# A change to a kernel

A Trainium2 kernel in raw Bass. Each change is traced through the code before it is run; then its result is given, and at the end why.

## The inputs

From the reference program:

~~~python
kernel_name = 'mk_gnn_resnorm_d1_gnn_r8_9aa351'
~~~

The reference program's inputs, by name, type and shape:

~~~text
x: float32 [4096, 512]
src: int32 [131072]
dst: int32 [131072]
edge_attr_8: float32 [131072, 8]
L0_gnn_Wq: float32 [512, 512]
L0_gnn_bq: float32 [512]
L0_gnn_Wk: float32 [512, 512]
L0_gnn_bk: float32 [512]
L0_gnn_Wv: float32 [512, 512]
L0_gnn_bv: float32 [512]
L0_gnn_Wo: float32 [512, 512]
L0_gnn_bo: float32 [512]
L0_gnn_ln1_g: float32 [512]
L0_gnn_ln1_b: float32 [512]
L0_gnn_ln2_g: float32 [512]
L0_gnn_ln2_b: float32 [512]
L0_gnn_W1: float32 [512, 1024]
L0_gnn_b1: float32 [1024]
L0_gnn_W2: float32 [1024, 512]
L0_gnn_b2: float32 [512]
~~~

## The kernel

This version passes the check below. Parts that the changes do not touch are left out, as marked.

~~~python
from contextlib import ExitStack
import concourse.bass as bass
from concourse import mybir
F32 = mybir.dt.float32
BF16 = mybir.dt.bfloat16
I32 = mybir.dt.int32
ALU = mybir.AluOpType
ACT = mybir.ActivationFunctionType
AX = mybir.AxisListType
P = 128
HEADS = 8
GROUP = 8
SUB = GROUP // 2
STREAMS = 8
# ... lines 15 to 20 stand in the diff
RESET_AT = 400
NO_COL = 1 << 20
def layer_kernel(nc, x, src, dst, edge_bias, Wq, bq, Wk, bk, Wv, bv, Wo, bo, ln1_g, ln1_b,
                 ln2_g, ln2_b, W1, b1, W2, b2, out):
    L, C = x.shape
    E = src.shape[0]
    HID = W1.shape[1]
    D = C // HEADS
    NT = L // P
    KT = C // P
    HT = HID // P
    HI = L // LO
    COLS = E // P
    STEPS = COLS // STREAMS
    SPI = STEPS // NT
# ... lines 36 to 45 stand in the diff
    records = nc.dram_tensor("records", [NBLK * GROUP, REC], F32, kind="Internal").ap()
    row_info = nc.dram_tensor("row_info", [L, 4], F32, kind="Internal").ap()
    row_key = nc.dram_tensor("row_key", [L], F32, kind="Internal").ap()
    rows_ranked = nc.dram_tensor("rows_ranked", [L, 4], F32, kind="Internal").ap()
    n_groups = nc.dram_tensor("n_groups", [1, NT], I32, kind="Internal").ap()
    qx = nc.dram_tensor("qx", [L, 2 * C], F32, kind="Internal").ap()
    kv = nc.dram_tensor("kv", [L, 2 * C], F32, kind="Internal").ap()
    blocks = records.rearrange("(n g) r -> n (g r)", g=GROUP)
    with ExitStack() as ctx:
        def sb(name, shape, dt=F32):
            return ctx.enter_context(nc.sbuf_tensor(name, shape, dt))
        def sem(name):
            return ctx.enter_context(nc.semaphore(name))
        region_a = sb("region_a", [P, 2 * GROUP * 2 * C])
        KV = [region_a[:, h * GROUP * 2 * C:(h + 1) * GROUP * 2 * C].rearrange("p (s c) -> p s c", s=GROUP)
# ... lines 61 to 65 left out
        x_in = region_a[:, COLS * (HEADS + 6):COLS * (HEADS + 6) + C]
        region_b = sb("region_b", [P, KT * C + KT * HID + HT * C])
        Wqkv = region_b[:, 0:3 * KT * C].rearrange("p (w k n) -> p w k n", w=3, k=KT)
        keys_all = region_b[:, 3 * KT * C:3 * KT * C + L]
# ... lines 70 to 76 stand in the diff
            pos_c[0] += words
            return v
        srcb = [part(STREAMS * P) for _ in range(2)]
        hib = [part(STREAMS * P)[0:HI, :] for _ in range(2)]
# ... lines 81 to 83 left out
        table_sb = part(STREAMS * LO)[0:HI, :]
        qx_row, kv_row = part(2 * C), part(2 * C)
        z1, zT1 = part(C), part(C)
# ... lines 87 to 99 stand in the diff
        lo_oh = [sb(f"lo_oh{i}", [P, STREAMS, LO], BF16) for i in range(2)]
        rank_w = sb("rank_w", [P, STREAMS])
# ... lines 102 to 104 left out
        iota_f = sb("iota_f", [P, P])
        part_i = sb("part_i", [P, 1], I32)
        part_f = sb("part_f", [P, 1])
        ident = sb("ident", [P, P])
# ... lines 109 to 116 stand in the diff
        hist = sb("hist", [HI, STREAMS, LO])
        start_tab = sb("start_tab", [HI, STREAMS, LO])
# ... lines 119 to 142 left out
        b1_half = sb("b1_half", [P, HT])
        stats = sb("stats", [P, 6])
# ... lines 145 to 151 stand in the diff
        rec = [sb(f"rec{i}", [P, GROUP, REC]) for i in range(2)]
        sc = [sb(f"sc{i}", [P, GROUP + 1, HEADS]) for i in range(2)]
        pr = [sb(f"pr{i}", [P, GROUP + 1, HEADS]) for i in range(2)]
        m_run = sb("m_run", [P, HEADS])
        m_new = sb("m_new", [P, HEADS])
        l_run = sb("l_run", [P, HEADS])
        l_sum = sb("l_sum", [P, HEADS])
        l_inv = sb("l_inv", [P, HEADS])
        bank = [ctx.enter_context(nc.psum_tensor(f"bank{i}", [P, 512], F32)) for i in range(8)]
        count_ps = bank[0][0:HI, :]
# ... lines 162 to 168 stand in the diff
        names = """kv00 kv01 kv10 kv11 rec_loaded src_loaded edges_loaded weights_loaded consts_a pad_ready
            table_cleared keys_ready turned turned_sb turned_out onehots_free onehots_ready hist_done prefix_in
# ... lines 171 to 205 stand in the diff
            with eng.Else():
                tile(0)
        @block.sync
        def _(sp):
# ... lines 210 to 249 left out
            with sp.Fori(0, NT) as it:
# ... lines 251 to 263 left out
                sp.sem_inc(S["sp_held"], 1)
                sp.dma_start(qx[bass.ts(it, P), 0:C], qx_row[:, 0:C]).then_inc(S["qkv_out"], 16)
                sp.dma_start(kv[bass.ts(it, P), :], kv_row).then_inc(S["qkv_out"], 16)
            sp.wait_ge(S["x_out"], 16 * NT)
            sp.wait_ge(S["phase1_pe"], 1)
            sp.wait_ge(S["phase1_dve"], 1)
            sp.dma_start(Wo_sb, Wo.rearrange("(k p) n -> p k n", p=P)).then_inc(S["weights2"], 16)
            sp.dma_start(W1_sb, W1.rearrange("(k p) n -> p k n", p=P)).then_inc(S["weights2"], 16)
            sp.dma_start(W2_sb, W2.rearrange("(k p) n -> p k n", p=P)).then_inc(S["weights2"], 16)
# ... lines 273 to 279 stand in the diff
                sp.wait_ge(S["row_used"], t)
                sp.dma_start(row_w[:, :], rows_ranked[bass.ts(t, P), :]).then_inc(S["row_loaded"], 16)
        @block.gpsimd
        def _(pool):
            def hold(semaphore, value):
                pool.wait_ge(semaphore, value)
                pool.sem_inc(S["pool_held"], 1)
            pool.iota(iota_i[:, :], pattern=[[1, P]], base=0, channel_multiplier=0).then_inc(S["consts_a"], 1)
            pool.iota(part_i[:, :], pattern=[[0, 1]], base=0, channel_multiplier=1).then_inc(S["consts_a"], 1)
            pool.iota(rid_i[:, :], pattern=[[1, LO]], base=0, channel_multiplier=LO).then_inc(S["consts_a"], 1)
            pool.memset(pad_rec[:, :, 0:HEADS], PAD_BIAS).then_inc(S["pad_ready"], 1)
            pool.memset(pad_rec[:, :, HEADS:HEADS + 1].bitcast(I32), NO_COL).then_inc(S["pad_ready"], 1)
# ... lines 292 to 310 left out
            pool.wait_ge(S["qkv_out"], 32 * NT)
            pool.wait_ge(S["x_out"], 16 * NT)
# ... lines 313 to 315 left out
            groups = pool.alloc_register("pool_groups")
            n_rec = pool.alloc_register("pool_recs")
            n_idx = pool.alloc_register("pool_idx")
# ... lines 319 to 349 stand in the diff
                    hold(S["rec_loaded"], pool.snap(n_rec) * 16)
                    hold(S["quiet"], pool.snap(n_resets))
                    pool.drain()
                    pool.dma_reset(range(DMA_COUNTS[0].num, DMA_COUNTS[-1].num + 1))
                    pool.sem_clear(range(DMA_COUNTS[0].num, DMA_COUNTS[-1].num + 1))
                    pool.reg_mov(n_rec, 0)
                    pool.reg_mov(since, 0)
# ... lines 357 to 384 stand in the diff
                pool.wait_ge(S["out_ready"], i + 1)
                pool.indirect_dma_start(out, bass.IndirectOffsetOnAxis(ap=out_idx[:, 0:1], axis=0),
                                        out_w, None).then_inc(S["out_sent"], 16)
            hold(S["rec_loaded"], pool.snap(n_rec) * 16)
            pool.wait_ge(S["out_sent"], 16 * NT)
        @block.scalar
        def _(act):
            for i, to in enumerate((qx_row, kv_row)):
                for b0 in range(0, TB, 4):
                    w = min(4, TB - b0) * P
                    act.wait_ge(S["turned"], i * ((TB + 3) // 4) + b0 // 4 + 1)
                    last = act.copy(to[:, b0 * P:b0 * P + w], bank[2 * i + b0 // 4][:, 0:w])
# ... lines 397 to 401 left out
            with act.Fori(0, NT) as it:
# ... lines 403 to 420 left out
                for c in range(KT):
                    last = act.activation(zT1[:, c * P:(c + 1) * P], turn_ps[:, c * P:(c + 1) * P], ACT.Identity,
                                          bias=ln1_cols[:, 1, c:c + 1], scale=ln1_cols[:, 0, c:c + 1])
# ... lines 424 to 428 left out
                for w, to in enumerate((qx_row[:, 0:C], kv_row[:, 0:C], kv_row[:, C:2 * C])):
                    act.wait_ge(S["qkv_done"], it * 3 + w + 1)
                    act.activation(to, qkv_ps[w][:, :], ACT.Copy, scale=SCALE if w == 0 else 1.0).then_inc(S["qkv_sb"], 1)
            act.drain()
            act.mul(b1_half[:, :], b1_col[:, :], 0.5).then_inc(S["phase1_act"], 1)
            act.drain()
            act.wait_ge(S["ng_out"], 16)
# ... lines 436 to 442 stand in the diff
                act.wait_ge(S["scT_ready"], n + 1)
                act.copy(scT_sb, scT_ps).then_inc(S["scT_sb_ready"], 1)
# ... lines 445 to 476 stand in the diff
                                          bias=ln2_cols[:, 1, c:c + 1], scale=ln2_cols[:, 0, c:c + 1])
                last.then_inc(S["z2_sb"], 1)
            def hidden(k):
                act.wait_ge(S["h_done"], k)
                for c in range(HT):
                    ps = h_ps[c // 4][:, (c % 4) * P:(c % 4 + 1) * P]
# ... lines 483 to 518 stand in the diff
                dve.wait_ge(semaphore, value)
                dve.sem_inc(S["dve_held"], 1)
# ... lines 521 to 524 left out
            dve.memset(zeros_bf[:, :], 0.0)
            dve.memset(ones[:, :], 1.0)
# ... lines 527 to 537 stand in the diff
            dve.wait_ge(S["src_loaded"], 16)
            dve.tensor_copy(src_f, int_a)
            dve.tensor_scalar(int_b, int_a, LO.bit_length() - 1, None, ALU.arith_shift_right)
# ... lines 541 to 649 left out
            def reset():
                with dve.If(dve.snap(loads[0]) > RESET_AT):
                    dve.reg_add(n_resets, n_resets, 1)
                    dve.drain().then_inc(S["quiet"], 1)
                    hold(S["restarted"], dve.snap(n_resets))
                    for r in loads:
                        dve.reg_mov(r, 0)
            def heads(ap):
                return ap.rearrange("p (h d) -> p h d", h=HEADS)
            def products(h):
                n = dve.snap(n_prods)
                loaded = dve.snap(loads[h]) * (16 * SUB) + 16 * SUB
# ... lines 662 to 670 stand in the diff
                n = dve.snap(n_acc)
# ... lines 672 to 736 stand in the diff
                dve.drain()
# ... lines 738 to 766 stand in the diff
            for i, of in enumerate((src_f, hi_f)):
                for b in range(TB):
                    last = pe.transpose(bank[2 * i + b // 4][:, (b % 4) * P:(b % 4 + 1) * P], of[:, b * P:(b + 1) * P], ident[:, :])
                    if b % 4 == 3 or b == TB - 1:
                        last.then_inc(S["turned"], 1)
            pe.wait_ge(S["turned_sb"], 2)
            pe.matmul(count_ps, zeros_bf[:, 0:HI], zeros_bf[:, :], start=True, stop=True)
            pe.sem_inc(S["onehots_free"], 2)
            pe.sem_inc(S["srcb_used"], 2)
            def count(b):
                for s in range(STREAMS):
                    last = pe.matmul(count_ps[:, s * LO:(s + 1) * LO], hi_oh[b][:, s, :], lo_oh[b][:, s, :],
# ... lines 779 to 825 left out
            pe.wait_ge(S["qkv_done"], 3 * NT)
            pe.sem_inc(S["phase1_pe"], 1)
            pe.wait_ge(S["qkv_sb"], 3 * NT)
            pe.wait_ge(S["sel_free"], STEPS + 1)
            pe.wait_ge(S["weights2"], 48)
            pe.wait_ge(S["ng_out"], 16)
            groups = pe.alloc_register("pe_groups")
            n_scT = pe.alloc_register("pe_scT")
# ... lines 834 to 854 stand in the diff
                pe.wait_ge(S["vT_sb_ready"], n + 1)
                pe.wait_ge(S["acc_taken"], n)
                for c in range(KT):
# ... lines 858 to 884 stand in the diff
                pe.matmul(wo_ps[:, :], ident[:, :], x_w, start=False, stop=False)
                pe.wait_ge(S["att_sb"], k)
# ... lines 887 to 897 stand in the diff
                        last = pe.matmul(h_ps[m // 4][:, (m % 4) * P:(m % 4 + 1) * P], W1_sb[:, c, m * P:(m + 1) * P],
                                         z2T[:, c * P:(c + 1) * P], start=c == 0, stop=c == KT - 1)
                last.then_inc(S["h_done"], 1)
            def down(k):
                pe.wait_ge(S["s_ready"], k)
                pe.matmul(y_ps[:, :], ones[:, :], bias2[:, C:2 * C], start=True, stop=False)
                pe.matmul(y_ps[:, :], ident[:, :], s_w, start=False, stop=False)
                pe.wait_ge(S["h_ready"], k)
                for m in range(HT):
                    last = pe.matmul(y_ps[:, :], hT[:, m * P:(m + 1) * P], W2_sb[:, m, :], start=False, stop=m == HT - 1)
# ... lines 908 to 927 stand in the diff
    "Wq", "bq", "Wk", "bk", "Wv", "bv", "Wo", "bo", "ln1_g", "ln1_b", "ln2_g", "ln2_b", "W1", "b1", "W2", "b2")]
def kernel(**inputs):
# ... lines 930 to 944 left out
~~~

## The check

Each version is built for the chip and then run in the instruction-level simulator with its race detector on. The run must end, and the outputs must be finite and agree with the reference within bounds. A version can fail by a data race, a semaphore race, a deadlock, NaN or inf, wrong values, a read of memory that it has not written, or a refusal by the build. The simulator fills memory that was never written with NaN and refuses most reads of bytes that still belong to an earlier tile.

## Change 1, to the kernel above

~~~diff
--- before.py
+++ after.py
@@ -15,6 +15,8 @@
 REC = 12
 LO = 64
 EPS = 1e-5
+PAIRS = GROUP // 2
+PEEL = 5
 PAD_BIAS = -3.0e38
 FLOOR = -1.0e38
 TINY = 1.0e-30
@@ -36,10 +38,11 @@
     TB = COLS // P
     RPP = L // P
     NBLK = E // GROUP + 2 * L
-    SH = GROUP * HEADS
+    SH = SUB * HEADS
+    FOLD = P // SH
     PADN = 96
     SCALE = float(D) ** -0.5
-    assert 2 * SH == P
+    assert FOLD == 4 and D % FOLD == 0 and NT > 1
     assert SPI % 2 == 0 and SPI * NT == STEPS and (NBLK * GROUP) % (P * PADN) == 0
     srcT = nc.dram_tensor("srcT", [COLS, P], F32, kind="Internal").ap()
     hiT = nc.dram_tensor("hiT", [COLS, P], F32, kind="Internal").ap()
@@ -70,7 +73,7 @@
         Wo_sb = region_b[:, 0:KT * C].rearrange("p (k n) -> p k n", k=KT)
         W1_sb = region_b[:, KT * C:KT * C + KT * HID].rearrange("p (k n) -> p k n", k=KT)
         W2_sb = region_b[:, KT * C + KT * HID:].rearrange("p (k n) -> p k n", k=HT)
-        region_c = sb("region_c", [P, 13440])
+        region_c = sb("region_c", [P, 13568])
         pos_c = [0]
         def part(words):
             v = region_c[:, pos_c[0]:pos_c[0] + words]
@@ -87,13 +90,13 @@
         greater = part(L // 2).bitcast(BF16)
         used_sort = pos_c[0]
         pos_c[0] = 0
-        q_w, x_w, stage = part(C), part(C), part(2 * C)
+        q_w, x_w, row_qx = part(C), part(C), part(2 * C)
         acc, att, attT = part(C), part(C), part(C)
         s_w, z2, z2T, out_w = part(C), part(C), part(C), part(C)
         th, hb, hT = part(HID), part(HID), part(HID)
         prods = part(GROUP * C).rearrange("p (s c) -> p s c", s=GROUP)
-        scT_sb, vT_sb = part(P), part(C)
-        assert max(used_sort, pos_c[0]) <= 13440
+        scT_sb, vT_sb = part(2 * P), part(C)
+        assert max(used_sort, pos_c[0]) <= 13568
         pad_rec = sb("pad_rec", [P, PADN, REC])
         rec_w = [sb(f"rec_w{i}", [P, STREAMS, REC]) for i in range(2)]
         hi_oh = [sb(f"hi_oh{i}", [P, STREAMS, HI], BF16) for i in range(2)]
@@ -109,8 +112,8 @@
         tri = sb("tri", [P, P])
         triT = sb("triT", [P, P])
         fold = sb("fold", [P, SH])
-        part_half = sb("part_half", [P, 1])
-        half_i = sb("half_i", [P, 1], I32)
+        quarter_f = sb("quarter_f", [P, 1])
+        quarter_i = sb("quarter_i", [P, 1], I32)
         ones = sb("ones", [1, P])
         zeros_bf = sb("zeros_bf", [P, STREAMS * LO], BF16)
         eps_t = sb("eps_t", [P, 1])
@@ -145,7 +148,7 @@
         mv = sb("mv", [P, 2])
         std = sb("std", [P, 1])
         rstd = sb("rstd", [P, 1])
-        perm = sb("perm", [P, NT + 1])
+        perm = sb("perm", [P, NT + 2])
         row_w = sb("row_w", [P, 4])
         idx = [sb(f"idx{i}", [P, 1], I32) for i in range(2)]
         out_idx = sb("out_idx", [P, 1], I32)
@@ -162,7 +165,7 @@
         sel_ps = [bank[1], bank[6]]
         turn_ps = bank[2]
         qkv_ps = bank[3:6]
-        scT_ps, sc_ps = bank[0][:, 0:P], bank[4][:, 0:SH]
+        scT_ps, sc_ps = bank[0][:, 0:2 * P], bank[4][:, 0:2 * SH]
         vT_ps, acc_ps = bank[1], bank[7]
         wo_ps = y_ps = bank[3]
         h_ps = bank[5:7]
@@ -171,35 +174,34 @@
             prefix_out info_ready info_out keys_loaded srcb0 srcb1 srcb_used hit_ready g_done sel_free oh1_ready
             counted1 table_ready pos_ready rec_ready scat0 scat1 x_loaded stats1 std1 z1_ready z1_turned z1_sb x_out
             qkv_done qkv_sb qkv_out rank_ready ranked ranked_loaded ng_ready ng_out phase1_dve phase1_act
-            phase1_pe weights2 row_loaded row_used stage_loaded q_ready x_ready idx_set bias_used prods_ready scT_ready
-            scT_sb_ready sc_summed sc_ready p_ready v_dve v_act y_taken summed0 summed1 vT_sb_ready acc_ready acc_taken
+            phase1_pe weights2 row_loaded row_used qx_loaded x_ready idx_set bias_used prods_ready scT_ready
+            scT_sb_ready sc_summed sc_ready p_ready v_dve v_act y_taken summed vT_sb_ready acc_ready acc_taken
             att_ready att_turned
             att_sb wo_done z2_ready z2_turned z2_sb h_done h_act h_ready y_done out_ready out_sent consts_c
-            q_used s_ready quiet restarted pool_held dve_held sp_held stats_end stats_mid std_end std_mid""".split()
+            s_ready quiet restarted pool_held dve_held sp_held stats_end stats_mid std_end std_mid""".split()
         S = {n: sem(n) for n in names}
         SRCB = [S["srcb0"], S["srcb1"]]
         SCAT = [S["scat0"], S["scat1"]]
         DMA_COUNTS = [S[n] for n in ("kv00", "kv01", "kv10", "kv11", "rec_loaded")]
         KVS = [[S["kv00"], S["kv01"]], [S["kv10"], S["kv11"]]]
-        SUMMED = [S["summed0"], S["summed1"]]
         block = ctx.enter_context(nc.Block())
         def load_count(eng, t):
             return eng.value_load(n_groups[0:1, bass.ds(t, 1)], min_val=1, max_val=NBLK)
-        def tile_groups(eng, n, f, body, between=None, after=None, reset=None):
-            body(f, first=True, more=n > 1, at_reset=False)
-            if between:
-                between()
-            with eng.If(n > 1):
-                body(1 - f, first=False, more=n > 2, at_reset=True)
-            if after:
-                after()
-            with eng.If(n > 2):
-                with eng.Fori(1, (n + 1) // 2) as i:
+        def tile_groups(eng, n, f, body, alone, reset=None):
+            body(f, 0)
+            for g in range(1, PEEL):
+                with eng.If(n > g):
+                    body((f + g) % 2, g)
+                with eng.Else():
+                    alone(g)
+            assert PEEL % 2
+            with eng.If(n > PEEL):
+                with eng.Fori(PEEL // 2, n // 2) as i:
                     if reset:
                         reset()
-                    body(f, first=False, more=n > i * 2 + 1, at_reset=False)
-                    with eng.If(n > i * 2 + 1):
-                        body(1 - f, first=False, more=n > i * 2 + 2, at_reset=True)
+                    body(1 - f, PEEL)
+                    with eng.If(n > i * 2 + 2):
+                        body(f, PEEL)
         def by_half(eng, groups, tile):
             with eng.If(eng.snap(groups) % 2 > 0):
                 tile(1)
@@ -273,7 +275,7 @@
             sp.wait_ge(S["ranked"], 16 * RPP)
             sp.dma_start(ranked_sb[:, :, :], rows_ranked.rearrange("(t p) w -> t p w", p=P)).then_inc(S["ranked_loaded"], 16)
             with nc.allow_non_contiguous_dma(reason="one word a row"):
-                sp.dma_start(perm[:, 1:], rows_ranked[:, 0:1].rearrange("(t p) w -> p (t w)", p=P)).then_inc(S["ranked_loaded"], 16)
+                sp.dma_start(perm[:, 2:], rows_ranked[:, 0:1].rearrange("(t p) w -> p (t w)", p=P)).then_inc(S["ranked_loaded"], 16)
                 sp.wait_ge(S["ng_ready"], 1)
                 sp.dma_start(n_groups.rearrange("a t -> t a"), ng_i[:, :]).then_inc(S["ng_out"], 16)
             with sp.Fori(0, NT) as t:
@@ -319,31 +321,42 @@
             n_out = pool.alloc_register("pool_outs")
             since = pool.alloc_register("pool_since")
             n_resets = pool.alloc_register("pool_resets")
-            for r in (groups, n_rec, n_idx, n_out, since, n_resets):
+            n_tiles = pool.alloc_register("pool_tiles")
+            for r in (n_tiles, groups, n_rec, n_idx, n_out, since, n_resets):
                 pool.reg_mov(r, 0)
             def load_records(h):
                 pool.reg_add(n_rec, n_rec, 1)
                 pool.indirect_dma_start(rec[h][:, :, :].rearrange("p s r -> p (s r)"), None, blocks,
                                         bass.IndirectOffsetOnAxis(ap=idx[h][:, 0:1], axis=0)).then_inc(S["rec_loaded"], 16)
-            def body(h, first, more, at_reset):
+            def send():
+                with pool.If(pool.snap(n_tiles) > 2):
+                    hold(S["out_ready"], pool.snap(n_out) + 1)
+                    pool.reg_add(n_out, n_out, 1)
+                    pool.indirect_dma_start(out, bass.IndirectOffsetOnAxis(ap=out_idx[:, 0:1], axis=0),
+                                            out_w, None).then_inc(S["out_sent"], 16)
+            def body(h, stage):
                 g = pool.snap(groups)
                 k = pool.snap(n_idx)
                 hold(S["rec_loaded"], pool.snap(n_rec) * 16)
-                for a in range(2):
-                    hold(SUMMED[a], g)
-                    for s in range(a * SUB, (a + 1) * SUB):
-                        pool.indirect_dma_start(KV[h][:, s, :], None, kv,
-                                                bass.IndirectOffsetOnAxis(ap=rec[h][:, s, HEADS:HEADS + 1].bitcast(I32), axis=0),
-                                                bounds_check=L - 1, oob_is_err=False).then_inc(KVS[h][a], 16)
+                for s in range(GROUP):
+                    if s % 2 == 0:
+                        hold(S["summed"], g * PAIRS + s // 2 + 1)
+                    pool.indirect_dma_start(KV[h][:, s, :], None, kv,
+                                            bass.IndirectOffsetOnAxis(ap=rec[h][:, s, HEADS:HEADS + 1].bitcast(I32), axis=0),
+                                            bounds_check=L - 1, oob_is_err=False).then_inc(KVS[h][s // SUB], 16)
                 pool.reg_add(groups, groups, 1)
                 if h == 0:
                     pool.reg_add(since, since, 1)
-                with pool.If(more):
-                    pool.tensor_scalar(idx[1 - h][:, :], idx[h][:, :], 1.0, row_w[:, 2:3], ALU.add, ALU.min).then_inc(S["idx_set"], 1)
-                    pool.reg_add(n_idx, n_idx, 1)
-                    hold(S["idx_set"], k + 1)
-                    hold(S["bias_used"], g + 1)
-                    load_records(1 - h)
+                pool.tensor_scalar(idx[1 - h][:, :], idx[h][:, :], 1.0, row_w[:, 2:3], ALU.add, ALU.min).then_inc(S["idx_set"], 1)
+                pool.reg_add(n_idx, n_idx, 1)
+                hold(S["idx_set"], k + 1)
+                hold(S["bias_used"], g + 1)
+                load_records(1 - h)
+                if stage == PEEL - 2:
+                    send()
+            def alone(stage):
+                if stage == PEEL - 2:
+                    send()
             def reset():
                 with pool.If(pool.snap(since) > RESET_AT):
                     pool.reg_add(n_resets, n_resets, 1)
@@ -357,28 +370,24 @@
                     pool.drain().then_inc(S["restarted"], 1)
             with pool.Fori(0, NT) as t:
                 n = load_count(pool, t)
+                pool.reg_add(n_tiles, n_tiles, 1)
                 hold(S["row_loaded"], t * 16 + 16)
                 hold(S["x_ready"], t)
-                pool.indirect_dma_start(stage, None, qx,
-                                        bass.IndirectOffsetOnAxis(ap=row_w[:, 0:1].bitcast(I32), axis=0)).then_inc(S["stage_loaded"], 16)
+                pool.indirect_dma_start(row_qx, None, qx,
+                                        bass.IndirectOffsetOnAxis(ap=row_w[:, 0:1].bitcast(I32), axis=0)).then_inc(S["qx_loaded"], 16)
                 def first_records(f):
                     k = pool.snap(n_idx)
+                    hold(S["rec_loaded"], pool.snap(n_rec) * 16)
                     pool.tensor_copy(idx[f][:, :], row_w[:, 1:2].bitcast(I32)).then_inc(S["idx_set"], 1)
                     pool.reg_add(n_idx, n_idx, 1)
                     hold(S["idx_set"], k + 1)
                     hold(S["bias_used"], pool.snap(groups))
                     load_records(f)
-                def send():
-                    with pool.If(t > 1):
-                        hold(S["out_ready"], pool.snap(n_out) + 1)
-                        pool.reg_add(n_out, n_out, 1)
-                        pool.indirect_dma_start(out, bass.IndirectOffsetOnAxis(ap=out_idx[:, 0:1], axis=0),
-                                                out_w, None).then_inc(S["out_sent"], 16)
                 def tile(f):
                     first_records(f)
-                    tile_groups(pool, n, f, body, between=send, reset=reset)
+                    tile_groups(pool, n, f, body, alone, reset)
                 by_half(pool, groups, tile)
-                hold(S["stage_loaded"], t * 16 + 16)
+                hold(S["qx_loaded"], t * 16 + 16)
                 hold(S["idx_set"], pool.snap(n_idx))
                 pool.engine_nop().then_inc(S["row_used"], 1)
             for i in range(max(NT - 2, 0), NT):
@@ -436,7 +445,8 @@
             groups = act.alloc_register("act_groups")
             n_scT = act.alloc_register("act_scT")
             n_vT = act.alloc_register("act_vT")
-            for r in (groups, n_scT, n_vT):
+            n_end = act.alloc_register("act_end")
+            for r in (groups, n_scT, n_vT, n_end):
                 act.reg_mov(r, 0)
             def take_scT():
                 n = act.snap(n_scT)
@@ -445,32 +455,17 @@
                 act.reg_add(n_scT, n_scT, 1)
             def take_vT():
                 n = act.snap(n_vT)
-                act.wait_ge(SUMMED[1], n + 2)
+                act.wait_ge(S["summed"], n * PAIRS + 3 * PAIRS)
                 act.wait_ge(S["acc_ready"], n)
                 act.copy(vT_sb, vT_ps[:, :]).then_inc(S["vT_sb_ready"], 1)
                 act.reg_add(n_vT, n_vT, 1)
-            def body(h, first, more, at_reset):
-                g = act.snap(groups)
-                if not first:
-                    take_vT()
-                act.wait_ge(S["sc_ready"], g + 1)
-                act.activation(pr[h][:, :, :], sc[h][:, :, :], ACT.Exp).then_inc(S["p_ready"], 1)
-                act.drain()
-                for s in range(SUB, GROUP):
-                    for hd in range(HEADS):
-                        v = KV[h][:, s, C + hd * D:C + (hd + 1) * D]
-                        last = act.activation(v, v, ACT.Copy, scale=pr[h][:, s, hd:hd + 1])
-                    if s == SUB:
-                        with act.If(more):
-                            take_scT()
-                last.then_inc(S["v_act"], 1)
-                act.reg_add(groups, groups, 1)
             def turn_att(k):
                 act.wait_ge(S["att_turned"], k)
                 act.copy(attT, turn_ps[:, :]).then_inc(S["att_sb"], 1)
+            def std_of(stats_sem, std_sem, k):
+                act.wait_ge(stats_sem, k)
+                act.activation(std[:, :], mv[:, 1:2], ACT.Sqrt, bias=eps_t[:, :]).then_inc(std_sem, 1)
             def turn_z2(k):
-                act.wait_ge(S["stats_mid"], k)
-                act.activation(std[:, :], mv[:, 1:2], ACT.Sqrt, bias=eps_t[:, :]).then_inc(S["std_mid"], 1)
                 act.wait_ge(S["z2_turned"], k)
                 for c in range(KT):
                     last = act.activation(z2T[:, c * P:(c + 1) * P], turn_ps[:, c * P:(c + 1) * P], ACT.Identity,
@@ -483,36 +478,60 @@
                     act.activation(th[:, c * P:(c + 1) * P], ps, ACT.Tanh, bias=b1_half[:, c:c + 1], scale=0.5)
                     last = act.activation(hb[:, c * P:(c + 1) * P], ps, ACT.Identity, bias=b1_half[:, c:c + 1], scale=0.5)
                 last.then_inc(S["h_act"], 1)
-            def final(k):
-                act.wait_ge(S["stats_end"], k)
-                act.activation(std[:, :], mv[:, 1:2], ACT.Sqrt, bias=eps_t[:, :]).then_inc(S["std_end"], 1)
             with act.Fori(0, NT) as t:
                 n = load_count(act, t)
-                act.wait_ge(S["stage_loaded"], t * 16 + 16)
-                act.wait_ge(S["q_used"], t)
-                act.copy(q_w, stage[:, 0:C]).then_inc(S["q_ready"], 1)
-                with act.If(t > 0):
-                    take_vT()
-                take_scT()
-                with act.If(t > 0):
-                    turn_att(t)
-                def between():
-                    with act.If(t > 0):
-                        turn_z2(t)
-                    act.wait_ge(S["wo_done"], t)
-                    act.wait_ge(S["s_ready"], t)
-                    act.copy(x_w, stage[:, C:2 * C]).then_inc(S["x_ready"], 1)
-                def after():
-                    with act.If(t > 0):
-                        hidden(t)
-                by_half(act, groups, lambda f: tile_groups(act, n, f, body, between, after))
-                with act.If(t > 0):
-                    final(t)
+                def norms(stage):
+                    if stage == 0:
+                        with act.If(t > 1):
+                            act.reg_add(n_end, n_end, 1)
+                            std_of(S["stats_end"], S["std_end"], act.snap(n_end))
+                    if stage == 2:
+                        with act.If(t > 0):
+                            std_of(S["stats_mid"], S["std_mid"], t)
+                def tail(stage):
+                    if stage == 0:
+                        with act.If(t > 0):
+                            turn_att(t)
+                    if stage == 2:
+                        with act.If(t > 0):
+                            turn_z2(t)
+                        act.wait_ge(S["wo_done"], t)
+                        act.wait_ge(S["s_ready"], t)
+                        act.copy(x_w, row_qx[:, C:2 * C]).then_inc(S["x_ready"], 1)
+                    if stage == 3:
+                        with act.If(t > 0):
+                            hidden(t)
+                def alone(stage):
+                    norms(stage)
+                    tail(stage)
+                def body(h, stage):
+                    g = act.snap(groups)
+                    take_scT()
+                    norms(stage)
+                    act.wait_ge(S["sc_ready"], g + 1)
+                    act.activation(pr[h][:, :, :], sc[h][:, :, :], ACT.Exp).then_inc(S["p_ready"], 1)
+                    if stage == 0:
+                        with act.If(t > 0):
+                            take_vT()
+                    else:
+                        take_vT()
+                    act.drain()
+                    for s in range(SUB, GROUP):
+                        for hd in range(HEADS):
+                            v = KV[h][:, s, C + hd * D:C + (hd + 1) * D]
+                            last = act.activation(v, v, ACT.Copy, scale=pr[h][:, s, hd:hd + 1])
+                        if s % 2:
+                            last.then_inc(S["v_act"], 1)
+                    act.reg_add(groups, groups, 1)
+                    tail(stage)
+                by_half(act, groups, lambda f: tile_groups(act, n, f, body, alone))
+            std_of(S["stats_end"], S["std_end"], NT - 1)
             take_vT()
             turn_att(NT)
+            std_of(S["stats_mid"], S["std_mid"], NT)
             turn_z2(NT)
             hidden(NT)
-            final(NT)
+            std_of(S["stats_end"], S["std_end"], NT)
         @block.vector
         def _(dve):
             def hold(semaphore, value):
@@ -527,11 +546,11 @@
             dve.memset(ones_lo[:, :], 1.0)
             dve.memset(eps_t[:, :], EPS)
             dve.drain()
-            dve.tensor_scalar(half_i[:, :], part_i[:, :], 1, None, ALU.arith_shift_right)
-            dve.drain()
-            dve.tensor_copy(part_half[:, :], half_i[:, :])
-            dve.drain()
-            dve.tensor_scalar(fold[:, :], iota_f[:, 0:SH], part_half[:, 0:1], None, ALU.is_equal)
+            dve.tensor_scalar(quarter_i[:, :], part_i[:, :], FOLD.bit_length() - 1, None, ALU.arith_shift_right)
+            dve.drain()
+            dve.tensor_copy(quarter_f[:, :], quarter_i[:, :])
+            dve.drain()
+            dve.tensor_scalar(fold[:, :], iota_f[:, 0:SH], quarter_f[:, 0:1], None, ALU.is_equal)
             dve.tensor_scalar(ident[:, :], iota_f[:, :], part_f[:, 0:1], None, ALU.is_equal)
             dve.tensor_scalar(tri[:, :], iota_f[:, :], part_f[:, 0:1], None, ALU.is_lt)
             dve.tensor_scalar(triT[:, :], iota_f[:, :], part_f[:, 0:1], None, ALU.is_gt)
@@ -662,9 +681,8 @@
                 dve.wait_ge(S["scT_ready"], n)
                 for a in range(2):
                     dve.wait_ge(KVS[h][a], loaded)
-                    last = dve.tensor_tensor(prods[:, a * SUB:(a + 1) * SUB, :], KV[h][:, a * SUB:(a + 1) * SUB, 0:C],
-                                             q_w.unsqueeze(1).broadcast_to([P, SUB, C]), ALU.mult)
-                last.then_inc(S["prods_ready"], 1)
+                    dve.tensor_tensor(prods[:, a * SUB:(a + 1) * SUB, :], KV[h][:, a * SUB:(a + 1) * SUB, 0:C],
+                                      q_w.unsqueeze(1).broadcast_to([P, SUB, C]), ALU.mult).then_inc(S["prods_ready"], 1)
                 dve.reg_add(n_prods, n_prods, 1)
                 dve.reg_add(loads[h], loads[h], 1)
             def add_sum():
@@ -672,65 +690,41 @@
                 dve.wait_ge(S["acc_ready"], n + 1)
                 dve.tensor_tensor(acc, acc, acc_ps[:, :], ALU.add).then_inc(S["acc_taken"], 1)
                 dve.reg_add(n_acc, n_acc, 1)
-            def body(h, first, more, at_reset):
-                g = dve.snap(groups)
-                with dve.If(more):
-                    if at_reset:
-                        reset()
-                    products(1 - h)
-                s_all = sc[h][:, 0:GROUP, :]
-                dve.wait_ge(S["sc_summed"], g + 1)
-                dve.tensor_tensor(s_all, sc_ps.rearrange("p (s h) -> p s h", s=GROUP), rec[h][:, :, 0:HEADS], ALU.add).then_inc(S["bias_used"], 1)
-                dve.drain()
-                dve.tensor_reduce(m_new[:, :], s_all.rearrange("p s h -> p h s"), AX.X, ALU.max)
-                dve.drain()
-                dve.tensor_tensor(m_new[:, :], m_new[:, :], m_run[:, :], ALU.max)
-                dve.drain()
-                dve.tensor_tensor(s_all, s_all, m_new[:, :].unsqueeze(1).broadcast_to([P, GROUP, HEADS]), ALU.subtract)
-                dve.tensor_tensor(sc[h][:, GROUP, :], m_run[:, :], m_new[:, :], ALU.subtract).then_inc(S["sc_ready"], 1)
-                dve.drain()
-                dve.tensor_copy(m_run[:, :], m_new[:, :])
-                if not first:
-                    add_sum()
-                dve.wait_ge(S["p_ready"], g + 1)
-                part_kv = KV[h][:, 0:SUB, C:2 * C].rearrange("p s (h d) -> p s h d", h=HEADS)
-                dve.tensor_tensor(part_kv, part_kv,
-                                  pr[h][:, 0:SUB, :].unsqueeze(3).broadcast_to([P, SUB, HEADS, D]),
-                                  ALU.mult).then_inc(S["v_dve"], 1)
-                dve.tensor_reduce(l_sum[:, :], pr[h][:, 0:GROUP, :].rearrange("p s h -> p h s"), AX.X, ALU.add)
-                dve.tensor_tensor(l_run[:, :], l_run[:, :], pr[h][:, GROUP, :], ALU.mult)
-                dve.drain()
-                dve.tensor_tensor(l_run[:, :], l_run[:, :], l_sum[:, :], ALU.add)
+            def scale_acc(h):
                 dve.tensor_tensor(heads(acc), heads(acc), pr[h][:, GROUP, :].unsqueeze(2).broadcast_to([P, HEADS, D]), ALU.mult)
                 dve.drain()
-                dve.reg_add(groups, groups, 1)
-            def norm_parts(stats_sem, std_sem, k):
+            def statistics(ps, stats_sem):
+                dve.bn_stats(stats[:, :], ps)
                 dve.drain()
                 dve.bn_aggr(mv[:, :], stats[:, :]).then_inc(stats_sem, 1)
-                dve.wait_ge(std_sem, k)
+            def residual_stats(k):
+                dve.wait_ge(S["wo_done"], k)
+                statistics(wo_ps[:, :], S["stats_mid"])
+            def residual(k):
+                dve.wait_ge(S["std_mid"], k)
                 dve.reciprocal(rstd[:, :], std[:, :])
                 dve.drain()
-            def residual(k):
-                dve.wait_ge(S["wo_done"], k)
                 dve.wait_ge(S["x_ready"], k)
-                dve.bn_stats(stats[:, :], wo_ps[:, :])
-                norm_parts(S["stats_mid"], S["std_mid"], k)
                 dve.tensor_scalar(z2, wo_ps[:, :], mv[:, 0:1], rstd[:, 0:1], ALU.subtract, ALU.mult).then_inc(S["z2_ready"], 1)
                 dve.tensor_tensor(s_w, wo_ps[:, :], x_w, ALU.add).then_inc(S["s_ready"], 1)
             def silu(k):
                 dve.wait_ge(S["h_act"], k)
                 dve.scalar_tensor_tensor(hT, th, 1.0, hb, ALU.add, ALU.mult).then_inc(S["h_ready"], 1)
-            def last_norm(k):
-                dve.wait_ge(S["y_done"], k)
-                dve.bn_stats(stats[:, :], y_ps[:, :])
-                norm_parts(S["stats_end"], S["std_end"], k)
-                dve.wait_ge(S["out_sent"], dve.snap(n_out) * 16)
+            def last_stats():
+                dve.wait_ge(S["y_done"], dve.snap(n_out) + 1)
+                statistics(y_ps[:, :], S["stats_end"])
+            def last_norm(column):
+                dve.wait_ge(S["std_end"], dve.snap(n_out) + 1)
+                dve.reciprocal(rstd[:, :], std[:, :])
+                dve.drain()
+                hold(S["out_sent"], dve.snap(n_out) * 16)
                 dve.reg_add(n_out, n_out, 1)
-                dve.tensor_copy(out_idx[:, :], perm[:, bass.ds(k, 1)].bitcast(I32))
+                dve.tensor_copy(out_idx[:, :], perm[:, column].bitcast(I32))
                 dve.tensor_scalar(out_w, y_ps[:, :], mv[:, 0:1], rstd[:, 0:1], ALU.subtract, ALU.mult).then_inc(S["y_taken"], 1)
                 dve.drain().then_inc(S["out_ready"], 1)
             def finish():
                 add_sum()
+                dve.drain()
                 dve.tensor_scalar(l_inv[:, :], l_run[:, :], TINY, None, ALU.max)
                 dve.drain()
                 dve.reciprocal(l_inv[:, :], l_inv[:, :])
@@ -738,29 +732,84 @@
                 dve.tensor_tensor(heads(att), heads(acc), l_inv[:, :].unsqueeze(2).broadcast_to([P, HEADS, D]), ALU.mult).then_inc(S["att_ready"], 1)
             with dve.Fori(0, NT) as t:
                 n = load_count(dve, t)
-                hold(S["q_ready"], t + 1)
-                by_half(dve, groups, products)
-                with dve.If(t > 0):
-                    finish()
-                dve.drain()
-                dve.memset(m_run[:, :], FLOOR)
-                dve.memset(l_run[:, :], 0.0)
-                dve.memset(acc, 0.0)
-                dve.drain()
-                def between():
-                    with dve.If(t > 0):
-                        residual(t)
-                def after():
-                    with dve.If(t > 0):
-                        silu(t)
-                by_half(dve, groups, lambda f: tile_groups(dve, n, f, body, between, after))
-                dve.drain().then_inc(S["q_used"], 1)
-                with dve.If(t > 0):
-                    last_norm(t)
+                dve.drain()
+                hold(S["qx_loaded"], t * 16 + 16)
+                dve.tensor_copy(q_w, row_qx[:, 0:C])
+                dve.drain()
+                def gap(stage):
+                    if stage == 0:
+                        with dve.If(t > 1):
+                            last_stats()
+                    if stage == 2:
+                        with dve.If(t > 0):
+                            residual_stats(t)
+                    if stage == 4:
+                        with dve.If(t > 0):
+                            silu(t)
+                def tail(stage):
+                    if stage == 0:
+                        with dve.If(t > 1):
+                            last_norm(bass.ds(t, 1))
+                    if stage == 2:
+                        with dve.If(t > 0):
+                            residual(t)
+                def alone(stage):
+                    gap(stage)
+                    tail(stage)
+                def body(h, stage):
+                    g = dve.snap(groups)
+                    products(h)
+                    if stage > 1:
+                        add_sum()
+                        dve.drain()
+                    if stage > 0:
+                        scale_acc(1 - h)
+                    gap(stage)
+                    if stage == 0:
+                        dve.memset(m_run[:, :], FLOOR)
+                    s_all = sc[h][:, 0:GROUP, :]
+                    dve.wait_ge(S["sc_summed"], g + 1)
+                    dve.tensor_tensor(s_all, sc_ps.rearrange("p (s h) -> p s h", s=GROUP), rec[h][:, :, 0:HEADS], ALU.add).then_inc(S["bias_used"], 1)
+                    dve.drain()
+                    dve.tensor_reduce(m_new[:, :], s_all.rearrange("p s h -> p h s"), AX.X, ALU.max)
+                    dve.drain()
+                    dve.tensor_tensor(m_new[:, :], m_new[:, :], m_run[:, :], ALU.max)
+                    dve.drain()
+                    dve.tensor_tensor(s_all, s_all, m_new[:, :].unsqueeze(1).broadcast_to([P, GROUP, HEADS]), ALU.subtract)
+                    dve.tensor_tensor(sc[h][:, GROUP, :], m_run[:, :], m_new[:, :], ALU.subtract).then_inc(S["sc_ready"], 1)
+                    dve.drain()
+                    dve.tensor_copy(m_run[:, :], m_new[:, :])
+                    dve.wait_ge(S["p_ready"], g + 1)
+                    part_kv = KV[h][:, 0:SUB, C:2 * C].rearrange("p s (h d) -> p s h d", h=HEADS)
+                    dve.tensor_tensor(part_kv, part_kv,
+                                      pr[h][:, 0:SUB, :].unsqueeze(3).broadcast_to([P, SUB, HEADS, D]),
+                                      ALU.mult).then_inc(S["v_dve"], 1)
+                    tail(stage)
+                    if stage == 0:
+                        with dve.If(t > 0):
+                            finish()
+                        dve.drain()
+                        dve.memset(l_run[:, :], 0.0)
+                        dve.memset(acc, 0.0)
+                    dve.tensor_reduce(l_sum[:, :], pr[h][:, 0:GROUP, :].rearrange("p s h -> p h s"), AX.X, ALU.add)
+                    dve.drain()
+                    dve.tensor_tensor(l_run[:, :], l_run[:, :], pr[h][:, GROUP, :], ALU.mult)
+                    dve.drain()
+                    dve.tensor_tensor(l_run[:, :], l_run[:, :], l_sum[:, :], ALU.add)
+                    dve.reg_add(groups, groups, 1)
+                by_half(dve, groups, lambda f: tile_groups(dve, n, f, body, alone, reset))
+                with dve.If(n > 1):
+                    add_sum()
+                    dve.drain()
+                by_half(dve, groups, lambda f: scale_acc(1 - f))
+            last_stats()
+            last_norm(slice(NT, NT + 1))
             finish()
+            residual_stats(NT)
             residual(NT)
             silu(NT)
-            last_norm(NT)
+            last_stats()
+            last_norm(slice(NT + 1, NT + 2))
         @block.tensor
         def _(pe):
             pe.wait_ge(S["keys_ready"], 1)
@@ -834,21 +883,25 @@
             n_acc = pe.alloc_register("pe_acc")
             for r in (groups, n_scT, n_acc):
                 pe.reg_mov(r, 0)
-            for a in range(2):
-                pe.sem_inc(SUMMED[a], 1)
+            pe.sem_inc(S["summed"], 2 * PAIRS)
             pe.sem_inc(S["bias_used"], 1)
             pe.sem_inc(S["y_taken"], 1)
-            prod_cols = prods.rearrange("p s (h j i) -> p i (s h) j", h=HEADS, j=2)
-            def sum_d():
+            prod_cols = prods.rearrange("p s (h j i) -> p i (s h) j", h=HEADS, j=FOLD)
+            def sum_d(a):
                 n = pe.snap(n_scT)
-                pe.wait_ge(S["prods_ready"], n + 1)
-                for i in range(D // 2):
-                    last = pe.matmul(scT_ps, prod_cols[:, i], ident[:, :], start=i == 0, stop=i == D // 2 - 1,
-                                     is_transpose=True)
-                last.then_inc(S["scT_ready"], 1)
+                pe.wait_ge(S["prods_ready"], n * 2 + a + 1)
+                for i in range(D // FOLD):
+                    last = pe.matmul(scT_ps[:, a * P:(a + 1) * P], prod_cols[:, i, a * SH:(a + 1) * SH], ident[:, :],
+                                     start=i == 0, stop=i == D // FOLD - 1, is_transpose=True)
+                if a == 1:
+                    last.then_inc(S["scT_ready"], 1)
+            def turn_scores():
+                n = pe.snap(n_scT)
                 pe.wait_ge(S["sc_ready"], n)
                 pe.wait_ge(S["scT_sb_ready"], n + 1)
-                pe.matmul(sc_ps, scT_sb, fold[:, :], start=True, stop=True).then_inc(S["sc_summed"], 1)
+                for a in range(2):
+                    last = pe.matmul(sc_ps[:, a * SH:(a + 1) * SH], scT_sb[:, a * P:(a + 1) * P], fold[:, :], start=True, stop=True)
+                last.then_inc(S["sc_summed"], 1)
                 pe.reg_add(n_scT, n_scT, 1)
             def turn_sum():
                 n = pe.snap(n_acc)
@@ -858,27 +911,29 @@
                     last = pe.transpose(acc_ps[:, c * P:(c + 1) * P], vT_sb[:, c * P:(c + 1) * P], ident[:, :])
                 last.then_inc(S["acc_ready"], 1)
                 pe.reg_add(n_acc, n_acc, 1)
-            def body(h, first, more, at_reset):
+            def sum_v(h, pair):
                 g = pe.snap(groups)
-                if not first:
-                    turn_sum()
-                with pe.If(more):
-                    sum_d()
-                pe.wait_ge(S["vT_sb_ready"], g)
-                for a in range(2):
-                    pe.wait_ge(S["v_act"] if a else S["v_dve"], g + 1)
-                    for s in range(a * SUB, (a + 1) * SUB):
-                        for c in range(KT):
-                            last = pe.matmul(vT_ps[:, c * P:(c + 1) * P], KV[h][:, s, C + c * P:C + (c + 1) * P], ident[:, :],
-                                             start=s == 0 and c == 0, stop=s == GROUP - 1, is_transpose=True,
-                                             skip_group_check=True)
-                    last.then_inc(SUMMED[a], 1)
+                if pair == 0:
+                    pe.wait_ge(S["vT_sb_ready"], g)
+                    pe.wait_ge(S["v_dve"], g + 1)
+                if pair >= PAIRS // 2:
+                    pe.wait_ge(S["v_act"], g * (PAIRS // 2) + pair - PAIRS // 2 + 1)
+                for s in (2 * pair, 2 * pair + 1):
+                    for c in range(KT):
+                        last = pe.matmul(vT_ps[:, c * P:(c + 1) * P], KV[h][:, s, C + c * P:C + (c + 1) * P], ident[:, :],
+                                         start=s == 0 and c == 0, stop=s == GROUP - 1, is_transpose=True,
+                                         skip_group_check=True)
+                last.then_inc(S["summed"], 1)
+            def last_pair(h):
+                sum_v(h, PAIRS - 1)
                 pe.reg_add(groups, groups, 1)
-            def out_proj(k):
+                turn_sum()
+            def turn_att(k):
                 pe.wait_ge(S["att_ready"], k)
                 for c in range(KT):
                     last = pe.transpose(turn_ps[:, c * P:(c + 1) * P], att[:, c * P:(c + 1) * P], ident[:, :])
                 last.then_inc(S["att_turned"], 1)
+            def out_proj(k):
                 pe.wait_ge(S["y_taken"], k)
                 pe.matmul(wo_ps[:, :], ones[:, :], bias2[:, 0:C], start=True, stop=False)
                 pe.wait_ge(S["x_ready"], k)
@@ -887,11 +942,12 @@
                 for c in range(KT):
                     last = pe.matmul(wo_ps[:, :], attT[:, c * P:(c + 1) * P], Wo_sb[:, c, :], start=False, stop=c == KT - 1)
                 last.then_inc(S["wo_done"], 1)
-            def up(k):
+            def turn_z2(k):
                 pe.wait_ge(S["z2_ready"], k)
                 for c in range(KT):
                     last = pe.transpose(turn_ps[:, c * P:(c + 1) * P], z2[:, c * P:(c + 1) * P], ident[:, :])
                 last.then_inc(S["z2_turned"], 1)
+            def up(k):
                 pe.wait_ge(S["z2_sb"], k)
                 for m in range(HT):
                     for c in range(KT):
@@ -908,20 +964,35 @@
                 last.then_inc(S["y_done"], 1)
             with pe.Fori(0, NT) as t:
                 n = load_count(pe, t)
-                with pe.If(t > 0):
-                    turn_sum()
-                sum_d()
-                with pe.If(t > 0):
-                    out_proj(t)
-                def between():
+                def alone(stage):
                     with pe.If(t > 0):
-                        up(t)
-                def after():
-                    with pe.If(t > 0):
-                        down(t)
-                by_half(pe, groups, lambda f: tile_groups(pe, n, f, body, between, after))
-            turn_sum()
+                        (turn_att, out_proj, turn_z2, up, down)[stage](t)
+                def body(h, stage):
+                    if stage == 0:
+                        with pe.If(t > 0):
+                            sum_v(1 - h, PAIRS - 2)
+                    else:
+                        sum_v(1 - h, PAIRS - 2)
+                    sum_d(0)
+                    sum_d(1)
+                    turn_scores()
+                    if stage == 0:
+                        with pe.If(t > 0):
+                            last_pair(1 - h)
+                    else:
+                        last_pair(1 - h)
+                    for pair in range(PAIRS // 2):
+                        sum_v(h, pair)
+                    if stage < PEEL:
+                        alone(stage)
+                by_half(pe, n_scT, lambda f: tile_groups(pe, n, f, body, alone))
+            def rest(h):
+                sum_v(h, PAIRS - 2)
+                last_pair(h)
+            by_half(pe, groups, rest)
+            turn_att(NT)
             out_proj(NT)
+            turn_z2(NT)
             up(NT)
             down(NT)
 _INS = ["x", "src", "dst", "edge_attr_8"] + ["L0_gnn_" + n for n in (
~~~

### Trace

1. Hunks in order.
 - Constants `PAIRS`=4 and `PEEL`=5. `SH` goes from 64 to 32, with `FOLD`=4.
 - `region_c` grows by 128 words and `scT_sb` doubles. `stage` becomes `row_qx`, and `fold` becomes [P,32], built from `quarter_i`/`quarter_f`.
 - `perm` gains a column; `scT_ps` is 256 columns of bank 0 and `sc_ps` 64 of bank 4.
 - Semaphores `summed0/1`, `q_ready`, `q_used` and `stage_loaded` go; `summed` and `qx_loaded` come.
 - `tile_groups` is peeled five deep with `alone` for missing stages. SP loads `perm[:, 2:]`.
 - Pool always prefetches records, waits by pair, and sends at stage 3.
 - ScalarE, VectorE and TensorE bodies are restaged; `prods_ready` and `v_act` now rise twice a group.

2. Do the loop trips cover each group once, on the right half? Groups 0..4 use `(f + g) % 2`. For n=6 the loop is `Fori(2, 3)`: i=2 runs group 5 on `1 - f`, and `n > 6` fails. For n=7 group 6 runs on `f`. For n=8, i=2,3 give 5, 6, 7. For n=1 only group 0 runs and stages 1..4 take `alone`. TensorE picks its half from `n_scT`, since its `groups` lags by one after tile 0; `rest` uses `groups` = total-1, the last group's parity. Coverage is exact.

3. Can a gather overwrite a KV slot still in use? Pool waits `g * PAIRS + s // 2 + 1`. TensorE starts `summed` at 8 and adds one per pair, so group g-2, pair p brings it to 8+4(g-2)+p+1 = 4g+p+1, the awaited value. For g=0, pair 3 the wait is 4, met by 8. The K half was read by `products`, before `v_dve`, which `sum_v` awaits. Closed.

4. `v_act` rises after s=5 and s=7. Pair 2 awaits 2g+1 and pair 3 awaits 2g+2. In the next body `sum_v(1 - h, PAIRS - 2)` runs before `groups` is raised, so g is the previous group. `take_vT` awaits 4n+12 = 8+4(n+1), all four pairs. Pair 0 of a new group awaits `vT_sb_ready` >= g, so bank 1 is evacuated before TensorE restarts it.

5. Scores. `prod_cols[:, i, a*SH:(a+1)*SH]` is 32 x 4 = 128 columns, transposed to partition 4*(s h)+j. `quarter_i` shifts by `FOLD.bit_length() - 1` = 2, so `fold` sums the four j partitions into column s h. Does the second `start` in bank 0 destroy half 0? The Trainium skill's PSUM page says that it clears bits over the bank, not data, and half 0's accumulation has ended. The two bank 4 matmuls are single-shot, so they keep their data too. TensorE awaits `sc_ready` >= n before rewriting `sc_ps` and `scT_sb_ready` before leaving `scT_ps`, so no other engine reads those banks while they are written.

6. `prods`: VectorE waits `scT_ready` >= n before overwriting. TensorE waits 2n+a+1, and VectorE alone increments. Half 1 may be written while TensorE reads half 0; the s ranges are disjoint. `scT_sb` is rewritten after `scT_ready` n+1, raised behind the earlier fold matmuls; matmuls complete in program order by the tensor engine page.

7. Records. The last body now loads `rec[1-h]` with no successor. The index is clamped by `row_w[:, 2:3]`. Next tile, `first_records` holds `rec_loaded` at `n_rec * 16` before rewriting `idx[f]`, so the stray DMA has finished with both index and target. `bias_used` >= groups gives biases through G-2, the previous real user of that half. A reset holds `rec_loaded` and zeroes `n_rec`; VectorE and Pool reach it before the same body, and their counts of half 0 agree.

8. `row_qx`. ScalarE no longer waits on the load. It reads `row_qx[:, C:2 * C]` in stage 2, after at least one `sc_ready` of that tile, and VectorE had held `qx_loaded` first. Pool's next load holds `x_ready` t, raised after that copy and after VectorE's `q_w` copy. `q_w` is now written by VectorE between drains, and only VectorE reads it.

9. Accumulator. Stage 0 finishes the old tile, drains and clears `acc`. Stage 1 scales zeros; stage 2 adds group 0 and scales by group 1's factor. After the tile, `n > 1` adds group n-2 and `scale_acc(1 - f)` applies the last factor; `finish` adds group n-1. Adds total (n-2)+1+1 = n, matching `turn_sum`; for n=1 only `finish` adds. Is `pr` still alive for the delayed scaling? Group g-2's factor is used in VectorE body g-1, before `sc_ready` of g-1, and the overwriting Exp awaits `sc_ready` of g. Closed.

10. Same-engine hazards on VectorE. The skill says that its pipeline flush does not make read-after-write safe, so explicit drains matter. `add_sum` is followed by a drain, `scale_acc` ends in one, and `finish` gains one. `memset(m_run)` is followed by a drain after the bias add before `m_run` is read. `memset(l_run)` is followed by `tensor_reduce` and a drain before the multiply. The final `l_run` add meets the next tile's leading `dve.drain()`, or the drain inside `last_stats` at the end. `mv` and `rstd` have drains as well.

11. Do the stage waits close a cycle, for t=2?
 - Stage 0: VectorE waits `y_done` 1 from tile 1's `down`; ScalarE supplies `std_end` 1 before Exp. `last_pair` gives `acc_ready` to `finish`, which gives `att_ready` to `turn_att`.
 - Stage 1: `out_proj` awaits `y_taken` 2: one initial, one from stage 0's `last_norm`.
 - Stage 2: `residual_stats` precedes ScalarE's `std_mid`, then `residual`, z2 and the transpose.
 - Stage 3 runs `up`, then `hidden`; stage 4 `silu`, then `down`.
 With n=1 the `alone` calls keep this order. In a middle body, TensorE needs only the previous group's `v_act` before scores, and `take_vT` follows Exp after `last_pair` is reachable. No cycle appears.

12. Output and ending. Tile t finishes tile t-2 with column t, matching `perm[:, 2:]`. After the loop n_out is NT-2, so `last_stats` awaits NT-1; columns NT and NT+1 follow. Pool sent NT-2 tiles and its tail sends two. VectorE holds `out_sent` before reusing `out_w` and `out_idx`. ScalarE's end order, `std_end` NT-1, `take_vT`, attention, `std_mid`, hidden, `std_end` NT, agrees with VectorE and TensorE.

13. Shared feed-forward banks. `wo_ps`/`y_ps` in bank 3 pass by `y_taken` and `s_ready`. `turn_ps` passes by `att_sb` and `z2_sb`, and `h_ps` by `h_ready` behind `h_act`. SBUF growth is about half a KiB per partition, partly offset by `fold`; the full total cannot be formed with lines left out. Initialisation of pad-lane KV bytes is in lines left out, and the change adds no new kind of read there.

14. Weighing: no fault was found. The riskiest new access is the unconditional record prefetch across tiles, closed by the added `hold(S["rec_loaded"], pool.snap(n_rec) * 16)` in `first_records`. Next is the later retirement of pairs 2 and 3, closed by the `summed` arithmetic. The remaining doubt is unseen lines and builder limits on the larger unrolled control flow. The forecast is a pass.

Verdict before the run: it passes the check (chance of passing: 81 in 100).

### Result

The version passed the check.

## Why change 1 passed

A near version failed with a data race:

~~~text
RaceCondition: Single-core race (core 0)
WRITE(idx1) without proper synchronization with prior op READ(idx1) that updates rec_loaded to 128, but this WRITE only waited on rec_loaded >= 112.
Prior Instruction I-1673 :  PL DMACopy out=[dt.float32@rec1_set:[[96, 128], [1, 96]]] in=[dt.float32@records_set:[[96, 24576], [1, 96]], dt.int32@idx1_set:[[1, 128], [1, 1]], R[Pool_last_index_1671]] queue=qPoolDynamic mode=Copy oob_is_err=True cce_op=AluOpType.bypass single_packet=False ant_dge_precooked=False  update:S[rec_loaded]+=16
Current Instruction I-510 :  PL TensorCopy out=[dt.int32@idx1_set:[[1, 128], [1, 1]]] in=[dt.int32@row_w_set+1:[[4, 128], [1, 1]]]  update:S[idx_set]++1
~~~

From that version to this one (the hunks that bear on the fault; 8 others are left out):

~~~diff
--- before.py
+++ after.py
@@ -378,8 +378,8 @@
                 def first_records(f):
                     k = pool.snap(n_idx)
+                    hold(S["rec_loaded"], pool.snap(n_rec) * 16)
                     pool.tensor_copy(idx[f][:, :], row_w[:, 1:2].bitcast(I32)).then_inc(S["idx_set"], 1)
                     pool.reg_add(n_idx, n_idx, 1)
                     hold(S["idx_set"], k + 1)
-                    hold(S["rec_loaded"], pool.snap(n_rec) * 16)
                     hold(S["bias_used"], pool.snap(groups))
                     load_records(f)
~~~

The easiest place to break is the record prefetch that `body` now issues unconditionally. After a tile's last group, `load_records(1 - h)` still starts an indirect DMA that reads `idx[1 - h]`, and no later body of that tile holds its count. The next tile's `first_records(f)` uses that same half and rewrites `idx[f]`.

What keeps it right is `hold(S["rec_loaded"], pool.snap(n_rec) * 16)` placed before `pool.tensor_copy(idx[f][:, :], ...)`. `n_rec` counts every load since the last reset, so the hold covers the stray DMA.

The near version had the same hold after the copy. Its message names exactly this pair: the DMACopy that reads idx1 brings `rec_loaded` to 128, while the TensorCopy that writes idx1 had waited only for 112, the hold of the preceding `body`, one load of 16 short. The missing wait is the one that the moved line supplies.

The rule comes from the message. The DMA page agrees: only the full increment shows that a DMA has landed, and issue on the same queue or engine is no substitute for waiting on it. The near version differs in eight other hunks, which are not printed; its message reports only the `idx1` pair, and the separate effect of those hunks is not run.

On a chip. No chip run of this version is shown, and a pass in the simulator leaves that open.

The trace in hindsight. The forecast was right. Step 7 decided it: it found the stray prefetch and the hold that covers both its index and its target, and the near version's message confirms the index part; it reports nothing on the target.

Step 10 holds; it leaves unmentioned that `memset(acc)` is ordered for the next body's `scale_acc` by the same drains.

Step 11 is too narrow in "TensorE needs only the previous group's `v_act` before scores": `sum_d` also awaits this group's `prods_ready`, and `turn_scores` awaits `sc_ready` and `scT_sb_ready`. Its conclusion that no cycle appears stands, since the run ended. 

Recounted: pair wait 4g+p+1, `take_vT` 4n+12, `prods_ready` 2n+a+1 all agree. Step 13 rested on left-out lines for the space total and pad lanes; the pass settles that the build accepts the size and the simulator met no unwritten read. Step 14's doubt about builder limits is settled as well.

To carry over. When a prefetch becomes unconditional, find the next writer of the DMA's index buffer as well as of its target, and check that the full completion count is awaited before that write, even on the issuing engine.
